# A change to a kernel

A Trainium2 kernel in raw Bass. Each change is traced through the code before it is run; then its result is given, and at the end why.

## The inputs

From the reference program:

~~~python
kernel_name = 'mk_early_fusion_embed_d4_tok_img1024_r4_ca3ba5'
~~~

The reference program's inputs, by name, type and shape:

~~~text
x: float32 [16, 3, 96, 96]
x_txt: int32 [16, 32]
L0_tok_W: float32 [256, 768]
L0_tok_b: float32 [256]
L0_tok_cls_token: float32 [1, 1, 256]
L0_tok_pos_embedding: float32 [1, 37, 256]
L0_txt_emb: float32 [8000, 256]
L0_txt_pos_emb: float32 [1024, 256]
L0_txt_A_diag: float32 [4, 64]
L0_txt_B: float32 [4, 256, 64]
L0_txt_C: float32 [4, 64, 256]
L0_txt_D: float32 [4, 256, 256]
L0_txt_w1: float32 [4, 256, 1024]
L0_txt_b1: float32 [4, 1024]
L0_txt_w2: float32 [4, 1024, 256]
L0_txt_b2: float32 [4, 256]
L0_txt_ln1_s: float32 [4, 256]
L0_txt_ln1_b: float32 [4, 256]
L0_txt_ln2_s: float32 [4, 256]
L0_txt_ln2_b: float32 [4, 256]
L0_txt_lnf_s: float32 [256]
L0_txt_lnf_b: float32 [256]
L0_attn_norm_w: float32 [256]
L0_attn_norm_b: float32 [256]
L0_attn_in_proj_w: float32 [1024, 256]
L0_attn_conv_w: float32 [512, 1, 4]
L0_attn_conv_b: float32 [512]
L0_attn_x_proj_w: float32 [33, 512]
L0_attn_dt_w: float32 [512, 1]
L0_attn_dt_b: float32 [512]
L0_attn_A_log: float32 [512, 16]
L0_attn_D_skip: float32 [512]
L0_attn_out_proj_w: float32 [256, 512]
L0_ffn_router_w0: float32 [256, 32]
L0_ffn_wg0: float32 [32, 256, 128]
L0_ffn_wu0: float32 [32, 256, 128]
L0_ffn_wd0: float32 [32, 128, 256]
L0_ffn_router_w1: float32 [256, 32]
L0_ffn_wg1: float32 [32, 256, 128]
L0_ffn_wu1: float32 [32, 256, 128]
L0_ffn_wd1: float32 [32, 128, 256]
L1_attn_c_attn_w: float32 [256, 768]
L1_attn_c_attn_b: float32 [768]
L1_attn_c_proj_w: float32 [256, 256]
L1_attn_c_proj_b: float32 [256]
L1_ffn_fast_b: float32 [16, 16]
L1_ffn_w_fc: float32 [1024, 256]
L1_ffn_w_proj: float32 [256, 1024]
L1_ffn_u: float32 [1024, 16]
L1_ffn_v: float32 [16, 256]
L1_ffn_gate: float32 []
L2_attn_Wq_w: float32 [256, 256]
L2_attn_Wq_b: float32 [256]
L2_attn_Wk_w: float32 [256, 256]
L2_attn_Wk_b: float32 [256]
L2_attn_Wv_w: float32 [256, 256]
L2_attn_Wv_b: float32 [256]
L2_attn_Wo_w: float32 [256, 256]
L2_attn_Wo_b: float32 [256]
L2_ffn_ln_gamma: float32 [256]
L2_ffn_ln_beta: float32 [256]
L2_ffn_fc1_q: int32 [256, 1024]
L2_ffn_fc1_scales: float32 [2, 1024]
L2_ffn_fc1_bias: float32 [1024]
L2_ffn_fc2_q: int32 [1024, 256]
L2_ffn_fc2_scales: float32 [8, 256]
L2_ffn_fc2_bias: float32 [256]
L3_attn_Wq: float32 [256, 256]
L3_attn_bq: float32 [256]
L3_attn_Wk: float32 [256, 256]
L3_attn_bk: float32 [256]
L3_attn_Wv: float32 [256, 256]
L3_attn_bv: float32 [256]
L3_attn_Wo: float32 [256, 256]
L3_attn_bo: float32 [256]
L3_ffn_router_w: float32 [8, 256]
L3_ffn_w1: float32 [256, 2048]
L3_ffn_w2: float32 [2048, 256]
~~~

## The kernel

This version passes the check below. Parts that the changes do not touch are left out, as marked.

~~~python
from contextlib import ExitStack, contextmanager
import numpy as np
import concourse.bass as bass
from concourse import mybir
ALU = mybir.AluOpType
ACT = mybir.ActivationFunctionType
F32 = mybir.dt.float32
BF16 = mybir.dt.bfloat16
I32 = mybir.dt.int32
AX_X = mybir.AxisListType.X
P = 128
D = 256
KD = D // P
BATCH = 16
PATCHES = 36
TEXT = 32
SEQ = 1 + PATCHES + TEXT
N = BATCH * SEQ
NCH = 3
CW = N // NCH
CHUNKS = [(c * CW, CW) for c in range(NCH)]
BANK = 512
# ... lines 23 to 34 left out
NQT = 2 + NHARD
# ... lines 36 to 39 left out
TAKEN = -3e38
GATHER_SEM = 109
SEM0 = 110
# ... lines 43 to 49 stand in the diff
    ("dt_w", 4), ("dt_b", 4), ("D_skip", 4), ("conv_w", 16), ("A_log", 64), ("c_attn_b", 6), ("c_proj_b", 2),
    ("gate", 1), ("Wq_b", 2), ("Wk_b", 2), ("Wv_b", 2), ("Wo_b", 2), ("gamma", 2), ("beta", 2), ("fc1_b", 8),
    ("fc2_b", 2), ("bq", 2), ("bk", 2), ("bv", 2), ("bo", 2),
# ... lines 53 to 58 left out
def stage(nc, *names):
    with ExitStack() as held:
        sems = [held.enter_context(nc.semaphore(name=n, num=SEM0 + i)) for i, n in enumerate(names)]
        with nc.Block() as block:
            yield (block, *sems)
        nc.all_engine_barrier(sems_to_clear=range(SEM0, SEM0 + len(names)))
def linker(eng, sem, start=0):
    count = [0]
    def link(ins):
        count[0] += 1
        ins.then_inc(sem, 1)
        eng.wait_ge(sem, start + count[0])
    return link
class Mem:
    def __init__(self, nc, dram):
# ... lines 74 to 76 left out
        self.xn = sb("xn", [P, KD, N])
# ... lines 78 to 80 left out
        self.big1 = sb("big1", [P, 8, N])
        self.big2 = sb("big2", [P, 8, N])
# ... lines 83 to 86 left out
        self.ident = sb("ident", [P, P])
        self.small = sb("small", [P, 2048])
        self.parts = sb("parts", [P, 2, N], BF16)
        self.pick = sb("pick", [P, 32 * P], BF16)
        self.ident_bf = sb("ident_bf", [P, P], BF16)
        self.order = sb("order", [ROWT, E0])
        self.ps = nc.alloc_psum_tensor("ps", [P, 8 * BANK], F32)
# ... lines 94 to 97 left out
    def bank(self, b, n=BANK, rows=P):
        return self.ps[0:rows, b * BANK:b * BANK + n]
# ... lines 100 to 149 left out
def linear(nc, m, src, w, n_in, n_out, chunks, drain, on="scalar", rows=P):
    with stage(nc, "product_ready", "product_taken", "drain_step") as (block, product_ready, product_taken, drain_step):
# ... lines 152 to 163 left out
        def take(eng):
            link = linker(eng, drain_step)
            g = 0
            for j in range(n_out):
                for o, n in chunks:
                    eng.wait_ge(product_ready, g + 1)
                    drain(j, o, n, m.bank(g % 8, n, rows), link).then_inc(product_taken, 1)
# ... lines 171 to 179 left out
def load(nc, *pairs):
    with stage(nc, "landed_sp", "landed_act") as (block, landed_sp, landed_act):
        @block.sync
        def _(sp):
            for dst, src in pairs[0::2]:
                sp.dma_start(dst, src).then_inc(landed_sp, 16)
            sp.wait_ge(landed_sp, 16 * len(pairs[0::2]))
        @block.scalar
        def _(act):
            for dst, src in pairs[1::2]:
                act.dma_start(dst, src).then_inc(landed_act, 16)
            if pairs[1::2]:
                act.wait_ge(landed_act, 16 * len(pairs[1::2]))
# ... lines 193 to 198 stand in the diff
        @block.sync
        def _(sp):
            sp.dma_start(m.vec[:, :], d["vec"]).then_inc(landed, 16)
# ... lines 202 to 211 stand in the diff
        def _(pool):
            nc.gpsimd.memset(m.eps[:, :], EPS)
            nc.gpsimd.memset(m.mean_w[:, :], 1.0 / D)
def patch_tokens(nc, m, d):
    kin = 6
    w = m.wa[:, 0:kin * D].rearrange("p (k n) -> p k n", k=kin)
# ... lines 218 to 222 left out
    half = BATCH // 2
    with stage(nc, "product_ready", "pos_ready", "step") as (block, product_ready, pos_ready, step):
        @block.tensor
        def _(pe):
            for j in range(KD):
                for c in range(2):
                    for k in range(kin):
                        ins = nc.tensor.matmul(m.bank(2 * j + c, half * PATCHES), w[:, k, j * P:j * P + P],
                                               patches[:, k, c * half * PATCHES:(c + 1) * half * PATCHES],
                                               start=k == 0, stop=k == kin - 1)
                    ins.then_inc(product_ready, 1)
        @block.vector
        def _(dve):
            for k in range(KD):
                nc.vector.tensor_scalar(pos[:, k, 1:37], pos[:, k, 1:37], m.v("tok_b", k), None,
                                        ALU.add).then_inc(pos_ready, 1)
                nc.vector.tensor_scalar(pos[:, k, 0:1], pos[:, k, 0:1], m.v("cls", k), None,
                                        ALU.add).then_inc(pos_ready, 1)
# ... lines 241 to 250 left out
def text_encoder(nc, m, d):
    nt = BATCH * TEXT
    flat1 = m.big1[:, :, :].rearrange("p a b -> p (a b)")
    x = flat1[:, 0:KD * nt].rearrange("p (k n) -> p k n", k=KD)
    xn = flat1[:, KD * nt:2 * KD * nt].rearrange("p (k n) -> p k n", k=KD)
    cen = flat1[:, 2 * KD * nt:3 * KD * nt].rearrange("p (k n) -> p k n", k=KD)
    sq = flat1[:, 3 * KD * nt:4 * KD * nt].rearrange("p (k n) -> p k n", k=KD)
    rows = flat1[:, 4 * KD * nt:6 * KD * nt].rearrange("p (j n) -> p j n", j=8)[:, 0:4, :]
    hid = m.big2[:, :, :].rearrange("p a b -> p (a b)")[:, 0:8 * nt].rearrange("p (k n) -> p k n", k=8)
    work = (cen, sq, m.small)
    idx = nc.alloc_sbuf_tensor("idx", [P, 4], I32)
# ... lines 262 to 265 left out
    gathered = nc.alloc_semaphore("gathered", num=GATHER_SEM)
# ... lines 267 to 281 left out
        def _(pool):
            pool.wait_ge(index_step, 3)
            for j in range(4):
                pool.indirect_dma_start(
                    rows[:, j, :], None, d["emb"], bass.IndirectOffsetOnAxis(ap=idx[:, j:j + 1], axis=0),
                ).then_inc(gathered, 16)
        @block.tensor
        def _(pe):
            pe.wait_ge(gathered, 64)
            for k in range(KD):
                for j in range(4):
                    ins = nc.tensor.transpose(m.bank(k)[:, j * P:j * P + P], rows[:, j, k * P:k * P + P],
                                              m.ident[:, :])
                ins.then_inc(turned, 1)
# ... lines 296 to 306 left out
    with nc.Fori(0, LAYERS) as layer:
# ... lines 308 to 310 left out
        with stage(nc, "input_ready", "decay_step", "scanned", "mixed") as (
                block, input_ready, decay_step, scanned, mixed):
            @block.scalar
            def _(act):
                nc.scalar.activation(a, m.lvec[0:STATE, L["A"]:L["A"] + 1], ACT.Sigmoid).then_inc(decay_step, 1)
# ... lines 316 to 330 left out
            def _(dve):
                dve.wait_ge(decay_step, 1)
                nc.vector.tensor_scalar(decay, fresh, a, None, ALU.mult).then_inc(decay_step, 1)
                dve.wait_ge(decay_step, 2)
                dve.wait_ge(input_ready, 1)
                nc.vector.tensor_tensor_scan(states, decay, m.bank(0, nt, STATE), 0.0, ALU.mult,
                                             ALU.add).then_inc(scanned, 1)
# ... lines 338 to 348 left out
def pieces(base, n):
    at = base
    while at < base + n:
# ... lines 352 to 357 stand in the diff
    xc, delta = m.big2[:, 0:4, :], m.big2[:, 4:8, :]
    w_in = m.wa[:, 0:2048].rearrange("p (k n) -> p k n", k=KD)
    w_dt = m.wa[:, 2048:2560].rearrange("p (k n) -> p k n", k=4)
    w_bc = m.wa[:, 2560:3072].rearrange("p (k n) -> p k n", k=4)
    w_out = m.wa[:, 3072:4096].rearrange("p (k n) -> p k n", k=4)
    neg_a = m.small[:, 1200:1264]
# ... lines 364 to 368 left out
    with stage(nc, "conv_step", "conv_ready", "rates_ready") as (block, conv_step, conv_ready, rates_ready):
        @block.vector
        def _(dve):
            link = linker(dve, conv_step)
            for k in range(4):
                link(nc.vector.tensor_scalar(xc[:, k, :], xi[:, k, :], m.v("conv_w", 4 * k + 3), m.v("conv_b", k),
                                             ALU.mult, ALU.add))
                to = xc[:, k, :].rearrange("p (b t) -> p b t", t=SEQ)
# ... lines 377 to 386 left out
        def _(act):
            c = VEC["A_log"][0]
            nc.scalar.activation(neg_a, m.vec[:, c:c + 64], ACT.Exp).then_inc(rates_ready, 1)
            for k in range(4):
                act.wait_ge(conv_ready, k + 1)
                nc.scalar.activation(xc[:, k, :], xc[:, k, :], ACT.Silu)
            for k in range(4):
                nc.scalar.activation(z[:, k, :], z[:, k, :], ACT.Silu)
# ... lines 395 to 397 left out
        def _(pe):
            for c, (o, n) in enumerate(CHUNKS):
                for k in range(4):
                    ins = nc.tensor.matmul(m.bank(c, n), w_dt[:, k, :], xc[:, k, o:o + n], start=k == 0, stop=k == 3)
                ins.then_inc(dt_ready, 1)
# ... lines 403 to 419 left out
        def _(dve):
            for k in range(4):
                dve.wait_ge(log_ready, k + 1)
                nc.vector.scalar_tensor_tensor(out=delta[:, k, :], in0=delta[:, k, :], scalar=0.0,
                                               in1=m.s1[:, k % 2, :], op0=ALU.max, op1=ALU.add).then_inc(dt_taken, 1)
            dve.wait_ge(dt_taken, 4)
            for k in range(4):
                nc.vector.tensor_tensor(xi[:, k, :], delta[:, k, :], xc[:, k, :], ALU.mult)
# ... lines 428 to 444 left out
    for k in range(4):
        u = xi[:, k, :]
        with stage(nc, "cleared", "skip_ready", "b_ready", "c_ready", "c_taken", "summed", "decay_ready",
# ... lines 448 to 520 left out
            def _(dve):
# ... lines 522 to 525 left out
                def step(i, s, peeled=False):
# ... lines 527 to 534 left out
                    nc.vector.tensor_tensor_scan(state[s], decay[s], inflow, 0.0, ALU.mult,
                                                 ALU.add).then_inc(scanned, 1)
# ... lines 537 to 548 left out
def route(nc, m, groups, experts, w, sigmoid):
    g_all = NROWT * groups
    ne = groups * experts
# ... lines 552 to 554 left out
    sc, key, one, two, tmp = (tile3(i) for i in range(5))
    order = m.order[0:ROWT, E0 - experts:E0].unsqueeze(1).broadcast_to([ROWT, g_all, experts])
    red = [m.small[0:ROWT, 32 * i:32 * i + g_all].unsqueeze(2) for i in range(4)]
    wide = lambda a: a.broadcast_to([ROWT, g_all, experts])
    parts = m.big2[:, :, :].rearrange("p a b -> p (a b)")[0:ROWT, 0:g_all * 64].bitcast(BF16).rearrange(
        "p (g s) -> p g s", s=P)
    half = NROWT // 2
    with stage(nc, "logits_ready", "logits_taken", "exp_ready", "route_step", "parts_ready", "turned",
# ... lines 563 to 565 left out
        def _(pe):
            for t in range(NROWT):
                at = (t // half) * BANK + (t % half) * ne
                for k in range(KD):
# ... lines 570 to 575 stand in the diff
                    at = (2 + 2 * g) * 2 * BANK + (t // 11) * 2 * BANK + (t % 11) * ROWT
                    ins = nc.tensor.transpose(m.ps_bf[:, at:at + ROWT], parts[:, t * groups + g, :],
                                              m.ident_bf[0:ROWT, 0:ROWT])
                ins.then_inc(turned, 1)
        @block.scalar
# ... lines 581 to 586 stand in the diff
                nc.scalar.copy(m.parts[:, g, 0:11 * ROWT], m.ps_bf[:, base:base + 11 * ROWT])
                nc.scalar.copy(m.parts[:, g, 11 * ROWT:N], m.ps_bf[:, base + 2 * BANK:base + 2 * BANK + ROWT])
        @block.vector
# ... lines 590 to 596 stand in the diff
                                           m.ps[0:ROWT, b * BANK:b * BANK + cols_ // 2].rearrange(
                                               "p (g e) -> p g e", e=experts)))
            if sigmoid:
# ... lines 600 to 603 left out
            else:
                link(nc.vector.tensor_reduce(red[0].squeeze(2), sc, AX_X, ALU.max))
                tt(sc, sc, wide(red[0]), ALU.subtract).then_inc(logits_taken, 1)
# ... lines 607 to 610 left out
            def first_of_max(of, best, out):
                link(nc.vector.tensor_reduce(best.squeeze(2), of, AX_X, ALU.max))
                link(tt(key, of, wide(best), ALU.is_equal))
                link(tt(key, key, order, ALU.mult))
                link(nc.vector.tensor_reduce(red[3].squeeze(2), key, AX_X, ALU.max))
                link(tt(out, order, wide(red[3]), ALU.is_equal))
# ... lines 617 to 737 stand in the diff
        def _(pe):
            for b in range(BATCH):
                if b >= 4:
                    pe.wait_ge(rows_taken, b - 3)
                for k in range(KD):
                    ins = nc.tensor.matmul(m.bank(b % 4, D, SEQ), m.xn[:, k, b * SEQ:(b + 1) * SEQ], w_v(k),
                                           start=k == 0, stop=k == KD - 1)
                ins.then_inc(rows_ready, 1)
        @block.scalar
        def _(act):
            for b in range(BATCH):
                act.wait_ge(rows_ready, b + 1)
                nc.scalar.copy(v[:, b, :], m.bank(b % 4, D, SEQ)).then_inc(rows_taken, 1)
def attend(nc, m, mask_dram, v_bias, topk):
    q, k = m.big1[:, 0:2, :], m.big1[:, 2:4, :]
    flat1 = m.big1[:, :, :].rearrange("p a b -> p (a b)")
    v = flat1[0:SEQ, 4 * N:4 * N + BATCH * D].rearrange("p (b n) -> p b n", b=BATCH)
    flat2 = m.big2[:, :, :].rearrange("p a b -> p (a b)")
    used = [0]
# ... lines 757 to 772 left out
    wide = lambda a: a.unsqueeze(2).broadcast_to([P, NQT, SEQ])
    load(nc, (mask, mask_dram), (head_of, m.dram["head_of"]))
    steps, ROUND = 2 * BATCH, 4
    def value(i, r, more=0):
        return i * ROUND + (r + more)
    def wait(eng, sem, i, r, more):
        n = value(i, r, more)
        if not (isinstance(n, int) and n <= 0):
            eng.wait_ge(sem, n)
    def batch(i, r):
        return bass.ds((i * 2 + r // 2) * SEQ, SEQ)
    def rounds(eng, step):
# ... lines 785 to 794 left out
    def shifted_by(i, r, more):
        return i + (r + more) // ROUND, (r + more) % ROUND
# ... lines 797 to 824 left out
            def step(i, r):
                if has(i, r, 2):
                    set_out_queries(*shifted_by(i, r, 2))
                if has(i, r, 0):
                    set_out_values(i, r)
# ... lines 830 to 858 left out
            def step(i, r):
                if has(i, r, 2):
                    scores(*shifted_by(i, r, 2))
                if has(i, r, 0):
                    turn(i, r)
                if has(i, r, -1):
                    output(*shifted_by(i, r, -1))
# ... lines 866 to 888 left out
            def step(i, r):
                if has(i, r, 1):
                    exp(*shifted_by(i, r, 1))
                if has(i, r, 0):
                    take_turned(i, r)
                if has(i, r, -1):
                    take_output(*shifted_by(i, r, -1))
# ... lines 896 to 934 left out
            def step(i, r):
                if has(i, r, 0):
                    divide(i, r)
                if has(i, r, 2):
                    shift(*shifted_by(i, r, 2))
# ... lines 940 to 977 left out
def attention2(nc, m, d):
# ... lines 979 to 982 left out
    flat1 = m.big1[:, :, :].rearrange("p a b -> p (a b)")
# ... lines 984 to 986 left out
    flat2 = m.big2[:, :, :].rearrange("p a b -> p (a b)")
    G = 4
# ... lines 989 to 992 left out
    red = [flat2[0:SEQ, 2500 + 8 * g:2500 + 8 * g + G] for g in range(BATCH // G)]
    att = m.s3
    load(nc, (mask, d["mask2"]))
    with stage(nc, "scores_ready", "abs_ready", "step", "shifted", "exp_ready", "weights_ready", "turned",
               "turned_taken", "out_ready", "out_taken") as (
            block, scores_ready, abs_ready, step, shifted, exp_ready, weights_ready, turned, turned_taken, out_ready, out_taken):
        wide = lambda a: a.unsqueeze(2).broadcast_to([SEQ, G, SEQ])
# ... lines 1000 to 1028 left out
        def _(act):
# ... lines 1030 to 1035 left out
            for g in tiles:
                act.wait_ge(turned, g + 1)
                nc.scalar.copy(turned_sb[g], m.bank(4 + g % 2, W, SEQ)).then_inc(turned_taken, 1)
# ... lines 1039 to 1043 left out
        def _(dve):
            link = linker(dve, step)
            for g in tiles:
# ... lines 1047 to 1050 left out
                nc.vector.tensor_tensor(s, s, wide(red[g]), ALU.subtract).then_inc(shifted, 1)
            for g in tiles:
                dve.wait_ge(exp_ready, g + 1)
                s = score[g].rearrange("p (i n) -> p i n", i=G)
                link(nc.vector.tensor_reduce(red[g], s, AX_X, ALU.add))
# ... lines 1056 to 1062 stand in the diff
    inv = scale[:, tiles:2 * tiles]
    sc = scale[:, 0:tiles]
    with stage(nc, "step") as (block, step):
# ... lines 1066 to 1080 left out
def ternary_mlp(nc, m, d):
    flat1 = m.big1[:, :, :].rearrange("p a b -> p (a b)")
# ... lines 1083 to 1094 left out
    with stage(nc, "mid_ready", "mid_taken", "turned", "turned_taken") as (
            block, mid_ready, mid_taken, turned, turned_taken):
        @block.tensor
        def _(pe):
# ... lines 1099 to 1102 left out
            for k in range(KD):
                for c in range(2):
                    b = 2 + 2 * k + c
                    for i in range(4):
                        j = 4 * c + i
                        to = m.ps[:, b * BANK + i * P:b * BANK + (i + 1) * P]
# ... lines 1109 to 1112 left out
            for g in range(4):
                b = 2 + g
                pe.wait_ge(turned_taken, g + 1)
                for i in range(2):
                    for j in range(2):
                        k = 2 * g + i
                        to = m.ps[:, b * BANK + (2 * i + j) * P:b * BANK + (2 * i + j + 1) * P]
# ... lines 1120 to 1142 left out
    flat1 = m.big1[:, :, :].rearrange("p a b -> p (a b)")
# ... lines 1144 to 1150 left out
        def _(dve):
            for w, q, s in ((w1, raw[0], raw[2]), (w2, raw[1], raw[3])):
                nc.vector.scalar_tensor_tensor(out=w, in0=q.bitcast(I32), scalar=-128.0, in1=s, op0=ALU.add,
                                               op1=ALU.mult)
# ... lines 1155 to 1172 left out
    flat1 = m.big1[:, :, :].rearrange("p a b -> p (a b)")
    nf = 16
    units = [(c, f) for c in range(NCH) for f in range(nf)]
    squared = [flat1[:, i * CW:(i + 1) * CW] for i in range(2)]
    hidden = [flat1[:, (2 + i) * CW:(3 + i) * CW] for i in range(2)]
# ... lines 1178 to 1206 left out
        def _(act):
            for u in range(len(units)):
                act.wait_ge(up_ready, u + 1)
                if u >= 2:
                    act.wait_ge(hidden_ready, u - 1)
                nc.scalar.activation(squared[u % 2], m.bank(u % 2, CW), ACT.Relu).then_inc(relu_ready, 1)
                act.wait_ge(relu_ready, u + 1)
                nc.scalar.activation(squared[u % 2], squared[u % 2], ACT.Square).then_inc(square_ready, 1)
# ... lines 1215 to 1233 left out
def lay_out(i):
# ... lines 1235 to 1282 left out
    pick = np.zeros((P, 32, P), np.float32)
    for part in range(3):
        for e in range(32):
            pick[32 * part + e, e, :] = 1
    d["pick"] = pick.reshape(P, -1)
# ... lines 1288 to 1295 stand in the diff
    d["c_proj"] = rows_to_partitions(t("L1_attn_c_proj_w"))
    for name in ("Wq", "Wk", "Wv", "Wo"):
        d["L2" + name] = rows_to_partitions(t("L2_attn_%s_w" % name).T)
        d["L3" + name] = rows_to_partitions(t("L3_attn_%s" % name).T)
    query = np.concatenate([np.tile(np.arange(EASY), HPC), np.tile(np.arange(EASY, SEQ), HPC),
# ... lines 1301 to 1323 left out
def store(nc, m, out):
    with stage(nc, "stored") as (block, stored):
        @block.sync
        def _(sp):
            sp.dma_start(out, m.h[:, :, :].rearrange("p k n -> p (k n)")).then_inc(stored, 16)
            sp.wait_ge(stored, 16)
STAGES = ["patch_tokens", "text_encoder", "selective_scan", "mixture0", "attention1", "ternary_mlp", "attention2",
          "dequantised_mlp", "attention3", "mixture3"]
def build(nc, d, out):
    m = Mem(nc, d)
# ... lines 1334 to 1339 stand in the diff
    ternary_mlp(nc, m, d)
    attention2(nc, m, d)
    dequantised_mlp(nc, m, d)
# ... lines 1343 to 1345 left out
def kernel(**inputs):
# ... lines 1347 to 1355 left out
    got = np.asarray(r.results[0]["out"]).reshape(P, KD, BATCH, SEQ)
    return np.ascontiguousarray(got.transpose(2, 3, 1, 0)).reshape(BATCH, SEQ, D)
~~~

## The check

Each version is built for the chip and then run in the instruction-level simulator with its race detector on. The run must end, and the outputs must be finite and agree with the reference within bounds. A version can fail by a data race, a semaphore race, a deadlock, NaN or inf, wrong values, a read of memory that it has not written, or a refusal by the build. The simulator fills memory that was never written with NaN and refuses most reads of bytes that still belong to an earlier tile. The race detector takes semaphore waits and drains, with what follows from them, as order. Queue order serves between TensorE's matmuls and transposes, except in the row-tile case below; on another engine it does not order a compute instruction's write after an earlier compute instruction's read, whatever the distance. It also counts as data races, when nothing orders them, two engines on one PSUM bank and 32-partition quadrant, reads included; two matmuls from different row tiles of one tiling mode into one bank and quadrant; and two Pool instructions in which different Q7 cores both read or both write the same 16 partitions, the cores being counted from each operand's start partition. A wait on an engine's compute instruction covers its earlier compute instructions. Most reads of SBUF or PSUM bytes last written under another tensor's name are refused, padding included.

## Change 1, to the kernel above

~~~diff
--- before.py
+++ after.py
@@ -43,7 +43,13 @@
 TOPK = 32
 ROWT = 92
 NROWT = N // ROWT
+MAX_BLOCKS = 98
+MAX_ROUNDS = 25
+TABLE = 4 * (MAX_ROUNDS + 1)
 E0, E3 = 32, 8
+ROUTE_AT = {"tri": (0, ROWT, ROWT), "ones": (96, P, P), "iota": (224, P, ROWT), "token": (352, NROWT, ROWT),
+            "place": (364, 1, P)}
+ROUTE_CONSTS = 365
 VEC = {}
 for _name, _n in (
     ("tok_b", 2), ("cls", 2), ("lnf_s", 2), ("lnf_b", 2), ("norm_w", 2), ("norm_b", 2), ("conv_b", 4),
@@ -193,6 +199,19 @@
 def full(t):
     return lambda k, o, n: t[:, k, o:o + n]
 def setup(nc, m, d):
+    rc = nc.alloc_sbuf_tensor("route_consts", [P, ROUTE_CONSTS], F32)
+    m.route_consts = {name: rc[0:rows, c:c + n] for name, (c, n, rows) in ROUTE_AT.items()}
+    m.pair_idx = nc.alloc_sbuf_tensor("pair_idx", [ROWT, 4 * NROWT], I32)[:, :]
+    m.slot_token = nc.alloc_sbuf_tensor("slot_token", [P, TABLE], I32)[:, :]
+    m.block_expert = nc.alloc_sbuf_tensor("block_expert", [1, TABLE], I32)[:, :]
+    m.rounds = nc.alloc_sbuf_tensor("rounds", [1, 1], I32)[:, :]
+    m.block_idx = [nc.alloc_sbuf_tensor("block_idx%d" % i, [P, 1], I32)[:, :] for i in range(4)]
+    m.zeros = nc.alloc_sbuf_tensor("zeros", [P, 4 * D], F32)
+    m.x_rows = nc.dram_tensor("x_rows", (N, D), F32).ap()
+    m.y_rows = nc.dram_tensor("y_rows", (TABLE * P, D), F32).ap()
+    m.y_cleared = nc.alloc_semaphore("y_cleared", num=GATHER_SEM + 58)
+    m.gathered = [nc.alloc_semaphore("gathered%d" % i, num=GATHER_SEM + 60 + i) for i in range(4)]
+    m.fetched = [nc.alloc_semaphore("fetched%d" % i, num=GATHER_SEM + 70 + i) for i in range(16)]
     m.eps = nc.alloc_sbuf_tensor("eps", [P, 1], F32)
     pick = m.big1[:, :, :].rearrange("p a b -> p (a b)")[:, 0:32 * P]
     with stage(nc, "landed") as (block, landed):
@@ -202,10 +221,11 @@
             sp.dma_start(m.ident[:, :], d["ident"]).then_inc(landed, 16)
             sp.dma_start(pick, d["pick"]).then_inc(landed, 16)
             sp.dma_start(m.order[:, :], d["order"]).then_inc(landed, 16)
-            sp.wait_ge(landed, 64)
+            sp.dma_start(rc[:, :], d["route_consts"]).then_inc(landed, 16)
+            sp.wait_ge(landed, 80)
         @block.vector
         def _(dve):
-            dve.wait_ge(landed, 64)
+            dve.wait_ge(landed, 80)
             nc.vector.tensor_copy(m.pick[:, :], pick)
             nc.vector.tensor_copy(m.ident_bf[:, :], m.ident[:, :])
         @block.gpsimd
@@ -352,6 +372,16 @@
         k = min(base + n, (at // BANK + 1) * BANK) - at
         yield at, at - base, k
         at += k
+def clear_results(nc, m):
+    with stage(nc, "zeroed") as (block, zeroed):
+        @block.vector
+        def _(dve):
+            nc.vector.memset(m.zeros[:, :], 0.0).then_inc(zeroed, 1)
+        @block.sync
+        def _(sp):
+            sp.wait_ge(zeroed, 1)
+            sp.dma_start(m.y_rows.rearrange("(p j r) n -> p j (r n)", p=P, r=4),
+                         m.zeros[:, :].unsqueeze(1).broadcast_to([P, TABLE // 4, 4 * D])).then_inc(m.y_cleared, 16)
 def selective_scan(nc, m, d):
     x2 = m.big2[:, 0:KD, :]
     xi, z = m.big1[:, 0:4, :], m.big1[:, 4:8, :]
@@ -570,6 +600,8 @@
                     ins = nc.tensor.matmul(m.ps[0:ROWT, at:at + ne], m.xn[:, k, t * ROWT:(t + 1) * ROWT],
                                            w[:, k, :], start=k == 0, stop=k == KD - 1)
             ins.then_inc(logits_ready, 1)
+            if not sigmoid:
+                return
             pe.wait_ge(parts_ready, 1)
             for g in range(groups):
                 for t in range(NROWT):
@@ -581,6 +613,8 @@
         def _(act):
             act.wait_ge(logits_taken, 1)
             nc.scalar.activation(sc, sc, ACT.Exp, scale=-1.0 if sigmoid else 1.0).then_inc(exp_ready, 1)
+            if not sigmoid:
+                return
             for g in range(groups):
                 act.wait_ge(turned, g + 1)
                 base = (2 + 2 * g) * 2 * BANK
@@ -590,7 +624,8 @@
         def _(dve):
             link = linker(dve, route_step)
             tt, ts = nc.vector.tensor_tensor, nc.vector.tensor_scalar
-            link(nc.vector.memset(parts, 0.0))
+            if sigmoid:
+                link(nc.vector.memset(parts, 0.0))
             dve.wait_ge(logits_ready, 1)
             for b in range(2):
                 link(nc.vector.tensor_copy(sc[:, b * (g_all // 2):(b + 1) * (g_all // 2), :],
@@ -617,121 +652,327 @@
             first_of_max(sc, red[0], one)
             link(nc.vector.scalar_tensor_tensor(out=tmp, in0=one, scalar=-4.0, in1=sc, op0=ALU.mult, op1=ALU.add))
             first_of_max(tmp, red[1], two)
+            if not sigmoid:
+                for r in red[0:2]:
+                    ts(r, r, 0.5, None, ALU.mult)
+                return
             link(tt(one, one, wide(red[0]), ALU.mult))
             link(tt(two, two, wide(red[1]), ALU.mult))
             link(tt(one, one, two, ALU.add))
-            if sigmoid:
-                link(tt(red[0], red[0], red[1], ALU.add))
-                link(ts(red[0], red[0], 1e-20, None, ALU.add))
-                link(nc.vector.reciprocal(red[0], red[0]))
-                link(tt(one, one, wide(red[0]), ALU.mult))
-            else:
-                link(ts(one, one, 0.5, None, ALU.mult))
+            link(tt(red[0], red[0], red[1], ALU.add))
+            link(ts(red[0], red[0], 1e-20, None, ALU.add))
+            link(nc.vector.reciprocal(red[0], red[0]))
+            link(tt(one, one, wide(red[0]), ALU.mult))
             for p in range(3):
                 part = parts[:, :, 32 * p:32 * p + experts]
                 link(nc.vector.tensor_copy(part, one))
                 if p < 2:
                     link(tt(one, one, part, ALU.subtract))
             nc.vector.engine_nop().then_inc(parts_ready, 1)
+FLOOR = 0.498046875
+MAGIC = 1.5 * 2.0 ** 23
 def mixture0(nc, m, d):
     wr = m.small[:, 1200:1200 + KD * 2 * E0].rearrange("p (k n) -> p k n", k=KD)
     load(nc, (wr, d["router"]))
     layernorm(nc, m, full(m.h), full(m.xn), CHUNKS)
     route(nc, m, 2, E0, wr, False)
-    per, groups = 4, 2
-    span = per * 768
-    units = [(g, c, e) for g in range(groups) for c in range(NCH) for e in range(per)]
-    nu = len(units)
-    w = [m.big1[:, :, :].rearrange("p a b -> p (a b)")[:, g * span:(g + 1) * span].rearrange(
-        "p (e n) -> p e n", e=per) for g in range(groups)]
+    blocks = dispatch(nc, m, d)
+    run_blocks(nc, m, d, blocks)
+    combine(nc, m, blocks)
+def dispatch(nc, m, d):
+    ne = 2 * E0
+    g_all = 2 * NROWT
+    wide_n = g_all * E0
+    flat1 = m.big1[:, :, :].rearrange("p a b -> p (a b)")
     flat2 = m.big2[:, :, :].rearrange("p a b -> p (a b)")
-    gated = [flat2[:, i * CW:(i + 1) * CW] for i in range(2)]
-    hidden = [flat2[:, (2 + i) * CW:(3 + i) * CW] for i in range(2)]
-    iters = E0 // per
-    with stage(nc, "weights_0", "weights_1", "gate_ready", "up_ready", "silu_ready", "hidden_step", "down_ready",
-               "sum_taken", "group_done") as (
-            block, weights_0, weights_1, gate_ready, up_ready, silu_ready, hidden_step, down_ready, sum_taken,
-            group_done):
-        weights = (weights_0, weights_1)
+    tile = lambda i, rows=ROWT: flat1[0:rows, i * 768:(i + 1) * 768]
+    one, two, both, slot, tmp = tile(2), tile(3), tile(1), tile(0), tile(4)
+    by_expert = lambda a: a.rearrange("p (t e) -> p t e", e=ne)
+    by_group = lambda a: a.rearrange("p (g e) -> p g e", e=E0)
+    before = flat1[:, 3840:3840 + wide_n]
+    c = m.route_consts
+    tri, ones, iota, token, place = c["tri"], c["ones"], c["iota"], c["token"], c["place"]
+    counts, n_blocks, ends, starts, hits = (flat1[:, 4700 + 64 * i:4764 + 64 * i] for i in range(5))
+    pair_slot, pair_block, pair_place = (flat1[0:ROWT, 5100 + 48 * i:5148 + 48 * i] for i in range(3))
+    expert_col = flat1[:, 5300:5301]
+    rounds_f = flat1[0:1, 5302:5303]
+    place_hot = [flat1[0:ROWT, 5400 + P * i:5400 + P * (i + 1)] for i in range(4)]
+    block_hot = [flat1[0:ROWT, 6000 + TABLE * i:6000 + TABLE * (i + 1)] for i in range(4)]
+    rows = flat2[0:ROWT, 0:NROWT * D].rearrange("p (t n) -> p t n", n=D)
+    x_rows, y_rows = m.x_rows, m.y_rows
+    pair_idx = m.pair_idx
+    slot_token, block_expert, rounds = m.slot_token, m.block_expert, m.rounds
+    half = wide_n // 2
+    pairs = 2 * g_all
+    with stage(nc, "both_ready", "sums_ready", "step", "pairs_ready", "hot_ready", "hot_used", "table_ready",
+               "experts_ready", "experts_turned", "rows_turned", "rows_taken", "rows_stored") as (
+            block, both_ready, sums_ready, step, pairs_ready, hot_ready, hot_used, table_ready, experts_ready,
+            experts_turned, rows_turned, rows_taken, rows_stored):
+        @block.tensor
+        def _(pe):
+            pe.wait_ge(both_ready, 1)
+            for b in range(2):
+                nc.tensor.matmul(m.bank(b, half, ROWT), tri[0:ROWT, 0:ROWT], both[:, b * half:(b + 1) * half],
+                                 start=True, stop=True)
+                ins = nc.tensor.matmul(m.bank(2 + b, half), ones[0:ROWT, :], both[:, b * half:(b + 1) * half],
+                                       start=True, stop=True)
+            ins.then_inc(sums_ready, 1)
+            for t in range(NROWT):
+                if t >= 2:
+                    pe.wait_ge(rows_taken, t - 1)
+                for k in range(KD):
+                    ins = nc.tensor.transpose(m.ps[0:ROWT, (4 + t % 2) * BANK + k * P:(4 + t % 2) * BANK + (k + 1) * P],
+                                              m.xn[:, k, t * ROWT:(t + 1) * ROWT], m.ident[:, :])
+                ins.then_inc(rows_turned, 1)
+            pe.wait_ge(experts_ready, 1)
+            nc.tensor.transpose(m.ps[0:1, 7 * BANK:7 * BANK + TABLE], expert_col[0:TABLE, :],
+                                m.ident[0:TABLE, 0:TABLE]).then_inc(experts_turned, 1)
+            for a in range(pairs):
+                pe.wait_ge(hot_ready, 2 * (a + 1))
+                nc.tensor.matmul(m.ps[:, 6 * BANK:6 * BANK + TABLE], place_hot[a % 4], block_hot[a % 4],
+                                 start=a == 0, stop=a == pairs - 1).then_inc(hot_used, 1)
+        @block.scalar
+        def _(act):
+            for t in range(NROWT):
+                act.wait_ge(rows_turned, t + 1)
+                nc.scalar.copy(rows[:, t, :], m.bank(4 + t % 2, D, ROWT)).then_inc(rows_taken, 1)
         @block.sync
         def _(sp):
-            for g in range(groups):
-                sp.dma_start(w[g].rearrange("p e n -> p (e n)"), d["experts"][0, g]).then_inc(weights[g], 16)
-            with sp.Fori(1, iters) as i:
-                for g in range(groups):
-                    sp.wait_ge(group_done, groups * (i - 1) + g + 1)
-                    sp.dma_start(w[g].rearrange("p e n -> p (e n)"), d["experts"][i, g]).then_inc(weights[g], 16)
+            sp.wait_ge(rows_taken, NROWT)
+            sp.dma_start(x_rows.rearrange("(t p) n -> p t n", p=ROWT), rows).then_inc(rows_stored, 16)
+            sp.wait_ge(rows_stored, 16)
+            sp.wait_ge(m.y_cleared, 16)
+        @block.vector
+        def _(dve):
+            link = linker(dve, step)
+            tt, ts = nc.vector.tensor_tensor, nc.vector.tensor_scalar
+            tt(both, one, two, ALU.add).then_inc(both_ready, 1)
+            link(nc.vector.memset(before[:, 0:ne], 0.0))
+            dve.wait_ge(sums_ready, 1)
+            per_bank = NROWT // 2
+            for t in range(NROWT):
+                total = m.ps[:, (2 + t // per_bank) * BANK + (t % per_bank) * ne:][:, 0:ne]
+                out = counts if t == NROWT - 1 else before[:, (t + 1) * ne:(t + 2) * ne]
+                link(tt(out, before[:, t * ne:(t + 1) * ne], total, ALU.add))
+            link(ts(n_blocks, counts, 1.0 / P, (P - 1.0) / P - FLOOR, ALU.mult, ALU.add))
+            link(ts(n_blocks, n_blocks, MAGIC, -MAGIC, ALU.add, ALU.add))
+            link(nc.vector.tensor_tensor_scan(ends, ones[:, 0:ne], n_blocks, 0.0, ALU.mult, ALU.add))
+            link(tt(starts, ends, n_blocks, ALU.subtract))
+            link(ts(hits, ends, place, None, ALU.is_le))
+            link(nc.vector.tensor_reduce(expert_col, hits, AX_X, ALU.add))
+            ts(expert_col, expert_col, ne - 1.0, None, ALU.min).then_inc(experts_ready, 1)
+            link(ts(rounds_f, ends[0:1, ne - 1:ne], 0.25, 0.75 - 0.375, ALU.mult, ALU.add))
+            link(ts(rounds_f, rounds_f, MAGIC, -MAGIC, ALU.add, ALU.add))
+            link(nc.vector.tensor_copy(rounds, rounds_f))
+            link(ts(starts, starts, float(P), None, ALU.mult))
+            for b in range(2):
+                link(tt(slot[:, b * half:(b + 1) * half], before[0:ROWT, b * half:(b + 1) * half],
+                        m.bank(b, half, ROWT), ALU.add))
+            link(tt(by_expert(slot), by_expert(slot),
+                    starts[0:ROWT, :].unsqueeze(1).broadcast_to([ROWT, NROWT, ne]), ALU.add))
+            for i, pick in enumerate((one, two)):
+                link(tt(tmp, pick, slot, ALU.mult))
+                link(nc.vector.tensor_reduce(pair_slot[:, i * g_all:(i + 1) * g_all], by_group(tmp), AX_X, ALU.add))
+            link(nc.vector.tensor_copy(pair_idx, pair_slot))
+            link(ts(pair_block, pair_slot, 1.0 / P, -FLOOR, ALU.mult, ALU.add))
+            link(ts(pair_block, pair_block, MAGIC, -MAGIC, ALU.add, ALU.add))
+            link(nc.vector.scalar_tensor_tensor(out=pair_place, in0=pair_block, scalar=-float(P), in1=pair_slot,
+                                                op0=ALU.mult, op1=ALU.add))
+            dve.wait_ge(experts_turned, 1)
+            link(nc.vector.tensor_copy(block_expert, m.ps[0:1, 7 * BANK:7 * BANK + TABLE]))
+            for a in range(pairs):
+                if a >= 4:
+                    dve.wait_ge(hot_used, a - 3)
+                t = (a % g_all) // 2
+                ts(place_hot[a % 4], iota[:, 0:P], pair_place[:, a:a + 1], None, ALU.is_equal).then_inc(hot_ready, 1)
+                ts(block_hot[a % 4], iota[:, 0:TABLE], pair_block[:, a:a + 1], token[:, t:t + 1], ALU.is_equal,
+                   ALU.mult).then_inc(hot_ready, 1)
+            dve.wait_ge(hot_used, pairs)
+            nc.vector.tensor_copy(slot_token, m.ps[:, 6 * BANK:6 * BANK + TABLE])
+    return x_rows, y_rows, pair_idx, slot_token, block_expert, rounds
+def run_blocks(nc, m, d, blocks):
+    x_rows, y_rows, _, slot_token, block_expert, rounds = blocks
+    ROUND = 4
+    flat1 = m.big1[:, :, :].rearrange("p a b -> p (a b)")
+    flat2 = m.big2[:, :, :].rearrange("p a b -> p (a b)")
+    w = [flat1[:, i * 768:(i + 1) * 768] for i in range(ROUND)]
+    xr = [flat1[:, 3072 + i * D:3072 + (i + 1) * D] for i in range(ROUND)]
+    xt = [flat1[:, 4096 + i * D:4096 + (i + 1) * D] for i in range(ROUND)]
+    gated = [flat2[:, i * P:(i + 1) * P] for i in range(ROUND)]
+    hidden = [flat2[:, 512 + i * P:512 + (i + 1) * P] for i in range(ROUND)]
+    y = [flat2[:, 1024 + i * D:1024 + (i + 1) * D] for i in range(ROUND)]
+    idx = m.block_idx
+    gathered = m.gathered
+    experts = d["experts"]
+    def value(i, r, more=0):
+        return i * ROUND + (r + more)
+    def wait(eng, sem, i, r, more):
+        n = value(i, r, more)
+        if not (isinstance(n, int) and n <= 0):
+            eng.wait_ge(sem, n)
+    def shifted_by(i, r, more):
+        return i + (r + more) // ROUND, (r + more) % ROUND
+    def all_rounds(eng, step, lead):
+        for t in range(-lead, ROUND):
+            step(t // ROUND, t % ROUND)
+        n = eng.value_load(rounds, min_val=2, max_val=MAX_ROUNDS)
+        with eng.Fori(1, n) as i:
+            for r in range(ROUND):
+                step(i, r)
+        return n
+    with stage(nc, "weights_0", "weights_1", "weights_2", "weights_3", "stored_0", "stored_1", "stored_2", "stored_3",
+               "index_ready", "rows_turned", "xt_ready", "gate_ready", "silu_ready", "hidden_ready", "down_ready",
+               "y_ready") as (
+            block, weights_0, weights_1, weights_2, weights_3, stored_0, stored_1, stored_2, stored_3, index_ready,
+            rows_turned, xt_ready, gate_ready, silu_ready, hidden_ready, down_ready, y_ready):
+        weights = (weights_0, weights_1, weights_2, weights_3)
+        stored = (stored_0, stored_1, stored_2, stored_3)
+        @block.sync
+        def _(sp):
+            def load_expert(i, r):
+                wait(sp, down_ready, i, r, 1 - ROUND)
+                e = sp.value_load(block_expert[0:1, bass.ds(value(i, r), 1)], min_val=0, max_val=2 * E0 - 1)
+                sp.dma_start(w[r], experts[bass.ds(e, 1)].squeeze(0)).then_inc(weights[r], 16)
+            def step(i, r):
+                n = value(i, r)
+                if not isinstance(n, int) or n >= 0:
+                    wait(sp, y_ready, i, r, 1)
+                    sp.dma_start(y_rows[bass.ds(n * P, P), :], y[r]).then_inc(stored[r], 16)
+                load_expert(*shifted_by(i, r, ROUND))
+            n = all_rounds(sp, step, ROUND)
+            for r in range(ROUND):
+                sp.wait_ge(stored[r], n * 16)
+                sp.wait_ge(weights[r], n * 16 + 16)
+        @block.gpsimd
+        def _(pool):
+            def gather(i, r):
+                wait(pool, rows_turned, i, r, 1 - ROUND)
+                nc.gpsimd.tensor_copy(idx[r], slot_token[:, bass.ds(value(i, r), 1)]).then_inc(index_ready, 1)
+                wait(pool, index_ready, i, r, 1)
+                pool.indirect_dma_start(xr[r], None, x_rows, bass.IndirectOffsetOnAxis(ap=idx[r], axis=0)).then_inc(
+                    gathered[r], 16)
+            def step(i, r):
+                gather(*shifted_by(i, r, ROUND))
+            n = all_rounds(pool, step, ROUND)
+            for r in range(ROUND):
+                pool.wait_ge(gathered[r], n * 16 + 16)
         @block.tensor
         def _(pe):
-            def first(i, u):
-                g, c, e = units[u]
-                o = c * CW
-                if c == 0 and e == 0:
-                    pe.wait_ge(weights[g], 16 * (i + 1))
-                if u >= 2:
-                    pe.wait_ge(hidden_step, 2 * (nu * i + u - 1))
-                b = u % 2
+            def turn(i, r):
+                pe.wait_ge(gathered[r], i * 16 + 16)
+                wait(pe, xt_ready, i, r, -1)
                 for k in range(KD):
-                    ins = nc.tensor.matmul(m.bank(b, CW), w[g][:, e, k * P:k * P + P], m.xn[:, k, o:o + CW],
-                                           start=k == 0, stop=k == KD - 1)
+                    to = (r % 2) * BANK + k * P
+                    ins = nc.tensor.transpose(m.ps[:, to:to + P], xr[r][:, k * P:(k + 1) * P], m.ident[:, :])
+                ins.then_inc(rows_turned, 1)
+            def gate_up(i, r):
+                pe.wait_ge(weights[r], i * 16 + 16)
+                wait(pe, xt_ready, i, r, 1)
+                wait(pe, hidden_ready, i, r, -1)
+                for half in range(2):
+                    to = (2 + r % 2) * BANK + half * P
+                    for k in range(KD):
+                        ins = nc.tensor.matmul(m.ps[:, to:to + P], w[r][:, half * D + k * P:half * D + (k + 1) * P],
+                                               xt[r][:, k * P:(k + 1) * P], start=k == 0, stop=k == KD - 1)
                 ins.then_inc(gate_ready, 1)
-                for k in range(KD):
-                    nc.tensor.matmul(m.bank(2 + b, CW), w[g][:, e, 256 + k * P:256 + k * P + P],
-                                     m.xn[:, k, o:o + CW], start=k == 0, stop=k == KD - 1)
-                nc.tensor.matmul(m.bank(4 + b, CW), m.pick[:, bass.ds((i * per + e) * P, P)],
-                                 m.parts[:, g, o:o + CW], start=True, stop=True).then_inc(up_ready, 1)
-            def down(i, u):
-                g, c, e = units[u]
-                pe.wait_ge(hidden_step, 2 * (nu * i + u + 1))
-                if e == 0 and not (isinstance(i, int) and u == 0):
-                    pe.wait_ge(sum_taken, KD * (nu // per) * i + KD * (u // per))
-                for j in range(KD):
-                    ins = nc.tensor.matmul(m.bank(6 + j, CW), w[g][:, e, 512 + j * P:512 + j * P + P],
-                                           hidden[u % 2], start=e == 0, stop=e == per - 1)
-                if e == per - 1:
-                    ins.then_inc(down_ready, 1)
-                    if c == NCH - 1:
-                        pe.wait_ge(down_ready, nu // per * i + u // per + 1)
-                        pe.sem_inc(group_done, 1)
-            def experts_of(i):
-                first(i, 0)
-                for u in range(nu):
-                    if u + 1 < nu:
-                        first(i, u + 1)
-                    down(i, u)
-            experts_of(0)
-            with pe.Fori(1, iters) as i:
-                experts_of(i)
+            def down(i, r):
+                wait(pe, hidden_ready, i, r, 1)
+                wait(pe, y_ready, i, r, -1)
+                nc.tensor.matmul(m.bank(4 + r % 2, D), hidden[r], w[r][:, 2 * D:3 * D], start=True,
+                                 stop=True).then_inc(down_ready, 1)
+            def step(i, r):
+                turn(*shifted_by(i, r, 2))
+                n = value(i, r, 1)
+                if not isinstance(n, int) or n >= 0:
+                    gate_up(*shifted_by(i, r, 1))
+                n = value(i, r)
+                if not isinstance(n, int) or n >= 0:
+                    down(i, r)
+            all_rounds(pe, step, 2)
         @block.scalar
         def _(act):
-            with act.Fori(0, iters) as i:
-                for u in range(nu):
-                    act.wait_ge(gate_ready, nu * i + u + 1)
-                    if u >= 2:
-                        act.wait_ge(hidden_step, 2 * (nu * i + u - 1))
-                    nc.scalar.activation(gated[u % 2], m.bank(u % 2, CW), ACT.Silu).then_inc(silu_ready, 1)
+            def step(i, r):
+                n = value(i, r, 1)
+                if not isinstance(n, int) or n >= 0:
+                    i1, r1 = shifted_by(i, r, 1)
+                    wait(act, gate_ready, i1, r1, 1)
+                    wait(act, hidden_ready, i1, r1, 1 - ROUND)
+                    nc.scalar.activation(gated[r1], m.ps[:, (2 + r1 % 2) * BANK:(2 + r1 % 2) * BANK + P],
+                                         ACT.Silu).then_inc(silu_ready, 1)
+                n = value(i, r)
+                if not isinstance(n, int) or n >= 0:
+                    wait(act, down_ready, i, r, 1)
+                    if not isinstance(i, int) or i >= 1:
+                        act.wait_ge(stored[r], i * 16)
+                    nc.scalar.copy(y[r], m.bank(4 + r % 2, D)).then_inc(y_ready, 1)
+            all_rounds(act, step, 1)
         @block.vector
         def _(dve):
-            def take_sum(i, s):
-                g, c, _ = units[s * per]
-                dve.wait_ge(down_ready, nu // per * i + s + 1)
-                for j in range(KD):
-                    out = m.h[:, j, c * CW:(c + 1) * CW]
-                    nc.vector.tensor_tensor(out, out, m.bank(6 + j, CW), ALU.add).then_inc(sum_taken, 1)
-            with dve.Fori(0, iters) as i:
-                for u in range(nu):
-                    g, c, e = units[u]
-                    dve.wait_ge(silu_ready, nu * i + u + 1)
-                    dve.wait_ge(up_ready, nu * i + u + 1)
-                    nc.vector.tensor_tensor(gated[u % 2], gated[u % 2], m.bank(2 + u % 2, CW),
-                                            ALU.mult).then_inc(hidden_step, 1)
-                    dve.wait_ge(hidden_step, 2 * (nu * i + u) + 1)
-                    nc.vector.tensor_tensor(hidden[u % 2], gated[u % 2], m.bank(4 + u % 2, CW),
-                                            ALU.mult).then_inc(hidden_step, 1)
-                    if e == 0 and u:
-                        take_sum(i, u // per - 1)
-                take_sum(i, nu // per - 1)
-                dve.wait_ge(sum_taken, KD * (nu // per) * (i + 1))
+            def step(i, r):
+                i2, r2 = shifted_by(i, r, 2)
+                wait(dve, rows_turned, i2, r2, 1)
+                wait(dve, gate_ready, i2, r2, 1 - ROUND)
+                nc.vector.tensor_copy(xt[r2], m.bank(r2 % 2, D)).then_inc(xt_ready, 1)
+                n = value(i, r, 1)
+                if not isinstance(n, int) or n >= 0:
+                    i1, r1 = shifted_by(i, r, 1)
+                    wait(dve, silu_ready, i1, r1, 1)
+                    wait(dve, down_ready, i1, r1, 1 - ROUND)
+                    at = (2 + r1 % 2) * BANK + P
+                    nc.vector.tensor_tensor(hidden[r1], gated[r1], m.ps[:, at:at + P], ALU.mult).then_inc(
+                        hidden_ready, 1)
+            all_rounds(dve, step, 2)
+def combine(nc, m, blocks):
+    _, y_rows, pair_idx, _, _, _ = blocks
+    g_all = 2 * NROWT
+    flat2 = m.big2[:, :, :].rearrange("p a b -> p (a b)")
+    ring = 16
+    got = [flat2[0:ROWT, i * D:(i + 1) * D] for i in range(ring)]
+    diag = [flat2[0:ROWT, ring * D + i * P:ring * D + i * P + ROWT] for i in range(8)]
+    weight = [m.small[0:ROWT, 32 * i:32 * i + g_all] for i in range(2)]
+    order = [(t, choice * g_all + 2 * t + g) for t in range(NROWT) for choice in range(2) for g in range(2)]
+    with stage(nc, "diag_ready", "used", "sum_taken") as (block, diag_ready, used, sum_taken):
+        @block.gpsimd
+        def _(pool):
+            for n, (_, a) in enumerate(order):
+                if n >= ring:
+                    pool.wait_ge(used, n - ring + 1)
+                pool.indirect_dma_start(got[n % ring], None, y_rows, bass.IndirectOffsetOnAxis(
+                    ap=pair_idx[:, a:a + 1], axis=0)).then_inc(m.fetched[n % ring], 16)
+        @block.vector
+        def _(dve):
+            def diagonal(n):
+                a = order[n][1]
+                if n >= 8:
+                    dve.wait_ge(used, n - 7)
+                nc.vector.tensor_scalar(diag[n % 8], m.ident[0:ROWT, 0:ROWT],
+                                        weight[a // g_all][:, a % g_all:a % g_all + 1], None,
+                                        ALU.mult).then_inc(diag_ready, 1)
+            for n in range(4):
+                diagonal(n)
+            for t in range(NROWT):
+                if t + 1 < NROWT:
+                    for n in range(4 * t + 4, 4 * t + 8):
+                        diagonal(n)
+                dve.wait_ge(used, 4 * (t + 1))
+                out = m.h[:, :, t * ROWT:(t + 1) * ROWT]
+                nc.vector.tensor_tensor(out, out, m.ps[:, (t % 2) * BANK:(t % 2) * BANK + KD * ROWT].rearrange(
+                    "p (k n) -> p k n", k=KD), ALU.add).then_inc(sum_taken, 1)
+        @block.tensor
+        def _(pe):
+            for t in range(NROWT):
+                if t >= 2:
+                    pe.wait_ge(sum_taken, t - 1)
+                for q in range(4):
+                    n = 4 * t + q
+                    pe.wait_ge(m.fetched[n % ring], 16 * (n // ring + 1))
+                    pe.wait_ge(diag_ready, n + 1)
+                    for k in range(KD):
+                        to = (t % 2) * BANK + k * ROWT
+                        ins = nc.tensor.matmul(m.ps[:, to:to + ROWT], got[n % ring][:, k * P:(k + 1) * P],
+                                               diag[n % 8], start=q == 0 and k == 0, stop=q == 3,
+                                               skip_group_check=True)
+                    ins.then_inc(used, 1)
 def value_rows(nc, m, w_v, v):
     with stage(nc, "rows_ready", "rows_taken") as (block, rows_ready, rows_taken):
         @block.tensor
@@ -1056,7 +1297,6 @@
                 link(nc.vector.reciprocal(red[g], red[g]))
                 nc.vector.tensor_tensor(s, s, wide(red[g]), ALU.mult).then_inc(weights_ready, 1)
     project(nc, m, w_o, lambda j: m.v("Wo_b", j))
-MAGIC = 1.5 * 2.0 ** 23
 def ternary(nc, m, w, tmp, scale, width):
     tiles = w.shape[1]
     wide = lambda a: a.unsqueeze(2).broadcast_to([P, tiles, width])
@@ -1288,8 +1528,14 @@
     d["router"] = rows_to_partitions(np.concatenate([t("L0_ffn_router_w0"), t("L0_ffn_router_w1")], axis=1))
     experts = [np.concatenate([rows_to_partitions(t("L0_ffn_wg%d" % g)), rows_to_partitions(t("L0_ffn_wu%d" % g)),
                                t("L0_ffn_wd%d" % g)], axis=2) for g in range(2)]
-    d["experts"] = np.ascontiguousarray(
-        np.stack(experts).reshape(2, 8, 4, P, 768).transpose(1, 0, 3, 2, 4).reshape(8, 2, P, 4 * 768))
+    d["experts"] = np.concatenate(experts, axis=0)
+    rc = np.zeros((P, ROUTE_CONSTS), f)
+    rc[:ROWT, 0:ROWT] = np.triu(np.ones((ROWT, ROWT), f), 1)
+    rc[:, 96:224] = 1
+    rc[:, 224:352] = np.arange(P)
+    rc[:, 352:364] = np.arange(NROWT)[None, :] * ROWT + np.arange(P)[:, None]
+    rc[:, 364] = np.arange(P)
+    d["route_consts"] = rc
     order = np.tile(np.arange(E0, 0, -1, dtype=f), (ROWT, 1))
     d["order"] = order
     d["c_attn"] = rows_to_partitions(t("L1_attn_c_attn_w"))
@@ -1334,6 +1580,7 @@
     setup(nc, m, d)
     patch_tokens(nc, m, d)
     text_encoder(nc, m, d)
+    clear_results(nc, m)
     selective_scan(nc, m, d)
     mixture0(nc, m, d)
     attention1(nc, m, d)
~~~

### Trace

1. Hunks in order.
- Constants: TABLE = 104, the ROUTE_AT columns.
- setup: rc [128,365], pair_idx, slot_token, block_expert, rounds, block_idx, zeros, DRAM x_rows and y_rows, semaphores 167, 169-172, 179-194; `landed` target 64 becomes 80.
- clear_results: zeroes y_rows, increments y_cleared.
- route: the non-sigmoid path skips parts, turns and ACT copies and leaves red[0], red[1] halved.
- mixture0: now dispatch (banks 0-7), run_blocks (banks 0-5, 16 stage semaphores), combine (banks 0-1).
- MAGIC moves up. d["experts"] becomes [64,128,768]; route_consts is added. build calls clear_results.

2. Setup. Five DMAs of 16 give 80, and SP and DVE both wait for 80. The largest printed stage list uses 110-125, so 167-194 do not meet it. New SBUF is about 6.6 KB per partition; the total cannot be formed from the printed lines.

3. clear_results. y_rows has 104*128 = 13312 rows; "(p j r)" with r=4 gives j=26, and the source is [128,26,1024]. The shapes agree. Does anything write y_rows before this DMA lands? Dispatch's SP has `sp.wait_ge(m.y_cleared, 16)`, then the stage barrier stands before run_blocks. m.zeros has no later writer.

4. route. The linker counts its own calls, so dropping the memset does not shift its values. PE, ACT and DVE all leave before parts_ready, so no wait is orphaned. `ts(r, r, 0.5...)` follows linked reduces and ends at the barrier. The old code computed 0.5*(one*red0+two*red1); the same weights now stay in small[0:24] and small[32:56]. `one` and `two` stay pure one-hots. Dispatch names them tile(2) and tile(3); the tile3 base stands in left-out lines, so this identity is not printed.

5. Dispatch counts. both has 768 columns, 384 per bank. tri is strictly upper, so bank b gives, for row p, the picks at smaller p. Banks 2 and 3 give totals on 128 partitions. t=0 writes before[64:128], t=5 reads bank 2 column 320, t=6 reads bank 3 column 0, t=11 writes counts. Each is linked. Regions: before 3840-4608, counts to hits 4700-5020, pair arrays 5100-5244, expert_col 5300, rounds_f 5302, hots 5400-5912 and 6000-6416. None overlap, and all stay below 8832.

6. Rounding. n_blocks adds 0.494140625: count 0 gives 0, 1 gives 0.50195 and so 1, 128 gives 1.494 and so 1, 129 gives 2. rounds adds 0.375: 4k gives k, 4k+1 gives k+0.625 and so k+1, 4k+3 gives k+1.125 and so k+1. pair_block: slot 127 gives 0.494 and so 0, slot 128 gives 0.502 and so 1. With 4416 pairs and 64 experts, blocks lie between 35 and 98, hence 9 to 25 rounds, inside min_val=2 and max_val=25.

7. Dispatch tables. hits counts ends <= block number, which is the expert index, clamped to 63. The transpose of [104,1] goes to bank 7 as [1,104]. DVE waits experts_turned. The hot loop: a=0 to 3 without a wait; a=4 waits hot_used 1; a=47 waits 44; PE waits 2(a+1). Bank 6 accumulates 48 matmuls with one start, and nothing else uses that bank meanwhile. Unfilled slots hold token 0, a legal row.

8. Dispatch rows. PE turns t into bank 4+t%2; t=2 waits rows_taken 1, t=11 waits 10. ACT reads the other bank or a completed one. The x_rows DMA waits rows_taken 12 and is then waited on. PE reaches experts_ready after twelve turns that need only ACT, so no cycle arises.

9. run_blocks, prologue. PE t=-2: step(-1,2) turns 0. t=-1: turn 1, gate_up 0. t=0: turn 2, gate_up 1, down 0. ACT t=-1: silu 0. DVE t=-2 copies 0; t=-1 copies 1 and makes hidden 0. SP and Pool load 0-3, then 4-7 during t=0..3.

10. Reuse, for block b.
- turn b waits xt_ready b-1, so copy b-2 has left bank b%2.
- copy b waits gate_ready b-3, freeing xt[b-4].
- gate_up b waits hidden_ready b-1, so hidden b-2 is done; it had waited for silu b-2, and bank 2+b%2 has neither reader left.
- DVE waits silu_ready b+1 before reading the half beside ACT's, so the two never share the bank.
- down b waits y_ready b-1 for bank 4+b%2.
- ACT waits stored[r] 16i before rewriting y[r].
- Gated waits hidden_ready b-3; hidden waits down_ready b-3.
All PSUM conflicts are closed.

11. DMA semaphores. The Trainium skill's DMA page warns that two DMAs in flight on one semaphore let partial counts mix. Gather b waits rows_turned b-3, so turn b-4 had already waited for its full count. The expert load of b waits down_ready b-3, and gate_up b-4 had waited for its weights. The store of b follows y_ready b+1, and ACT had waited for the previous store. The idx copy is followed by an index_ready wait of b+1.

12. Last trip, n rounds. Loads and gathers reach 4n+3, at most 103: column 103 exists. They need down_ready 4n (downs 0..4n-1 supply 4n) and rows_turned 4n (turns reach 4n+1, count 4n+2). gate_up 4n, silu 4n and hidden 4n all have partners. SP waits 16n and 16n+16, Pool 16n+16, so nothing is in flight when semaphores clear.

13. Could the lockstep deadlock? down b needs hidden b (DVE step b-1), which needs silu b (ACT step b-1), which needs gate_up b (PE step b-1), which precedes down b. copy b+1, ahead of hidden b, needs turn b+1 (PE step b-1). Every arrow goes backwards.

14. Layout. Gate weights are at 0-255, up at 256-511, down at 512-767, as the old code read them; experts stacked on axis 0 match g*32+e. hidden.T @ w[512:768] gives [token, 256], the y row.

15. combine. There are 48 gathers on 16 semaphores; n=16 waits used 1, n=47 waits 32. PE waits 16, 32, 48. got ends at 4096 and diag at 5120. diagonal 8 waits used 1, already reachable with diagonals 0-7 made. PE t=2 waits sum_taken 1 for bank 0. Does start only at q=0,k=0 leave k=1 right? The skill's PSUM page says that first_mm clears the whole bank's bits, and a later matmul overwrites clear ones; k=1 uses disjoint columns, so it overwrites and then adds. The output spans 128 partitions and 184 columns. `skip_group_check` is set on these matmuls, so the group check does not apply to them.

16. Builder matters. value_load of `rounds` on all five engines and `Fori(1, n)` with a runtime bound are new; their legality rests on the builder and no printed line contradicts it. rounds is int32 and written before the barrier.

17. Weighing. No fault is found. The riskiest access is the y_rows gather by pair_idx: it is closed by the SP waits on stored[r] of n*16 and the barrier, and slots stay inside the written blocks. What remains is the register bound on five engines, unseen tile bases and space. The forecast is a pass.

Verdict before the run: it passes the check (chance of passing: 84 in 100).

### Result

The version passed the check.

## Why change 1 passed

A near version failed with a semaphore race:

~~~text
SemaphoreRace: DVE (I-61) waits for semaphore $110 landed >= 64, which can be met by SP (I-52) (incremented it to 16), SP (I-53) (incremented it to 32), SP (I-54) (incremented it to 48), SP (I-55) (incremented it to 64) and also by SP (I-53) (incremented it to 32), SP (I-54) (incremented it to 48), SP (I-55) (incremented it to 64), SP (I-56) (incremented it to 80): on hardware the wait may pass after either.
~~~

From that version to this one:

~~~diff
--- before.py
+++ after.py
@@ -207,4 +207,8 @@
     m.rounds = nc.alloc_sbuf_tensor("rounds", [1, 1], I32)[:, :]
     m.block_idx = [nc.alloc_sbuf_tensor("block_idx%d" % i, [P, 1], I32)[:, :] for i in range(4)]
+    m.zeros = nc.alloc_sbuf_tensor("zeros", [P, 4 * D], F32)
+    m.x_rows = nc.dram_tensor("x_rows", (N, D), F32).ap()
+    m.y_rows = nc.dram_tensor("y_rows", (TABLE * P, D), F32).ap()
+    m.y_cleared = nc.alloc_semaphore("y_cleared", num=GATHER_SEM + 58)
     m.gathered = [nc.alloc_semaphore("gathered%d" % i, num=GATHER_SEM + 60 + i) for i in range(4)]
     m.fetched = [nc.alloc_semaphore("fetched%d" % i, num=GATHER_SEM + 70 + i) for i in range(16)]
@@ -222,5 +226,5 @@
         @block.vector
         def _(dve):
-            dve.wait_ge(landed, 64)
+            dve.wait_ge(landed, 80)
             nc.vector.tensor_copy(m.pick[:, :], pick)
             nc.vector.tensor_copy(m.ident_bf[:, :], m.ident[:, :])
@@ -369,4 +373,14 @@
         yield at, at - base, k
         at += k
+def clear_results(nc, m):
+    with stage(nc, "zeroed") as (block, zeroed):
+        @block.vector
+        def _(dve):
+            nc.vector.memset(m.zeros[:, :], 0.0).then_inc(zeroed, 1)
+        @block.sync
+        def _(sp):
+            sp.wait_ge(zeroed, 1)
+            sp.dma_start(m.y_rows.rearrange("(p j r) n -> p j (r n)", p=P, r=4),
+                         m.zeros[:, :].unsqueeze(1).broadcast_to([P, TABLE // 4, 4 * D])).then_inc(m.y_cleared, 16)
 def selective_scan(nc, m, d):
     x2 = m.big2[:, 0:KD, :]
@@ -686,6 +700,5 @@
     block_hot = [flat1[0:ROWT, 6000 + TABLE * i:6000 + TABLE * (i + 1)] for i in range(4)]
     rows = flat2[0:ROWT, 0:NROWT * D].rearrange("p (t n) -> p t n", n=D)
-    x_rows = nc.dram_tensor("x_rows", (N, D), F32).ap()
-    y_rows = nc.dram_tensor("y_rows", (TABLE * P, D), F32).ap()
+    x_rows, y_rows = m.x_rows, m.y_rows
     pair_idx = m.pair_idx
     slot_token, block_expert, rounds = m.slot_token, m.block_expert, m.rounds
@@ -729,4 +742,5 @@
             sp.dma_start(x_rows.rearrange("(t p) n -> p t n", p=ROWT), rows).then_inc(rows_stored, 16)
             sp.wait_ge(rows_stored, 16)
+            sp.wait_ge(m.y_cleared, 16)
         @block.vector
         def _(dve):
@@ -1567,4 +1581,5 @@
     patch_tokens(nc, m, d)
     text_encoder(nc, m, d)
+    clear_results(nc, m)
     selective_scan(nc, m, d)
     mixture0(nc, m, d)
~~~

The setup stage is the easiest place to break. One semaphore, `landed`, counts every load on SP, and the change adds a fifth: `sp.dma_start(rc[:, :], d["route_consts"]).then_inc(landed, 16)`. The total becomes 5 x 16 = 80, so both waiters must ask for 80. The passing version has `sp.wait_ge(landed, 80)` and, on DVE, `dve.wait_ge(landed, 80)`.

The near version kept `dve.wait_ge(landed, 64)` beside five DMAs. Its message lists two sets that meet 64: I-52 to I-55, or a mix with I-53 to I-56. The second can do so without the first load having landed. That load is `m.vec`, which DVE does not read in this stage, but on hardware 64 of 80 increments give no assurance that `pick` or `m.ident`, which it does read, is wholly in SBUF.

The deciding rule comes from the message, and the Trainium skill's DMA page agrees: a DMA's engines finish independently, so with several DMAs in flight on one semaphore a smaller count does not tell which data landed. Here nothing orders the fifth DMA after the DVE wait or after the other four, so only the full total leaves one way to be met.

The later per-slot semaphores (`weights`, `stored`, `gathered`, `fetched`) rest on the same rule. Each transfer there is issued only after the slot's previous one was waited for in full.

The trace in hindsight. The forecast was right. Step 2 decided it, with "SP and DVE both wait for 80", though in one line and without saying what a stale 64 would allow. Step 11 applied the same rule to the ring semaphores.

Step 15 has one false number: "diag at 5120". The last slice starts at 4096 + 7 x 128 = 4992 and is 92 wide, so it ends at 5084; no overlap follows.

Step 4 rested on the left-out `tile3` base, step 2 on a space total that could not be formed, and step 16 on the builder accepting a runtime `Fori` bound on five engines. The pass settles these three for the build and simulator.

To carry over. When a DMA is added to a group that shares one completion semaphore, recount the total and check the wait on every engine, since, unless the added DMA is ordered after the wait or after the increments it counts, an old partial total can be met without one of the earlier loads having landed.
